# A change to a kernel

A Trainium2 kernel in raw Bass. Each change is traced through the code before it is run; then its result is given, and at the end why.

## The inputs

From the reference program:

~~~python
kernel_name = 'mk_gps_d2_gnn_r64_843e61'
~~~

The reference program's inputs, by name, type and shape:

~~~text
x: float32 [128, 768]
src: int32 [2048]
dst: int32 [2048]
L0_gnn_W1: float32 [768, 6144]
L0_gnn_a_src1: float32 [8, 768]
L0_gnn_a_dst1: float32 [8, 768]
L0_gnn_b1: float32 [6144]
L0_gnn_W2: float32 [6144, 768]
L0_gnn_a_src2: float32 [1, 768]
L0_gnn_a_dst2: float32 [1, 768]
L0_gnn_b2: float32 [768]
L0_mix_Wqkv: float32 [2304, 768]
L0_mix_Wp: float32 [768, 768]
L0_mix_bp: float32 [768]
L0_mix_w_q: float32 [12, 64]
L0_mix_w_k: float32 [12, 64]
L0_ffn_w_router: float32 [8, 768]
L0_ffn_expert_bias: float32 [8]
L0_ffn_Wg: float32 [8, 1536, 768]
L0_ffn_Wu: float32 [8, 1536, 768]
L0_ffn_Wd: float32 [8, 768, 1536]
L0_ffn_sg: float32 [1536, 768]
L0_ffn_su: float32 [1536, 768]
L0_ffn_sd: float32 [768, 1536]
L1_gnn_W1: float32 [768, 256]
L1_gnn_a_src1: float32 [4, 64]
L1_gnn_a_dst1: float32 [4, 64]
L1_gnn_b1: float32 [256]
L1_gnn_W2: float32 [256, 256]
L1_gnn_a_src2: float32 [1, 256]
L1_gnn_a_dst2: float32 [1, 256]
L1_gnn_b2: float32 [256]
L1_gnn_Wm1: float32 [256, 256]
L1_gnn_bm1: float32 [256]
L1_gnn_Wm2: float32 [256, 768]
L1_gnn_bm2: float32 [768]
L1_mix_w_qkv: float32 [768, 2304]
L1_mix_w_proj: float32 [768, 768]
L1_mix_b_proj: float32 [768]
L1_ffn_P: float32 [8, 768, 16]
L1_ffn_C: float32 [8, 64, 16]
L1_ffn_W1: float32 [8, 64, 16, 32]
L1_ffn_b1: float32 [8, 64, 32]
L1_ffn_W2: float32 [8, 64, 32, 16]
L1_ffn_b2: float32 [8, 64, 16]
L1_ffn_G1: float32 [128, 256]
L1_ffn_g1b: float32 [256]
L1_ffn_G2: float32 [256, 768]
L1_ffn_g2b: float32 [768]
~~~

## The kernel

This version passes the check below. Parts that the changes do not touch are left out, as marked.

~~~python
from contextlib import ExitStack
import concourse.bass as bass
from concourse import mybir
P = 128
N = 128
D = 768
KD = D // P
HALF = D // 2
SLOT = 3072
R = 6
S = 3
H0 = 8
FS = 27
FB = 512
QKV0 = 0
TAIL0 = 27
FFN0 = 32
L1 = FFN0 + 3 * FS
NCH = L1 + 12
F32 = mybir.dt.float32
F32R = mybir.dt.float32r
BF16 = mybir.dt.bfloat16
I32 = mybir.dt.int32
U32 = mybir.dt.uint32
ALU = mybir.AluOpType
ACT = mybir.ActivationFunctionType
AX = mybir.AxisListType.X
PC = {}
_at = 0
for _n, _w in (("a1T", 96), ("b1", P), ("wr", 48), ("ebias", 8), ("gb1", 2), ("gb2", 2), ("bm1", 2), ("fg1b", 2)):
    PC[_n] = (_at, _at + _w)
    _at += _w
NSMALL = _at
FP, FB2, FCST = 2048, 2048 + D, 2048 + D + P
FCC, FG1 = 2048, 2560
FW2, FG2 = (2048, 0), 1024
PR0 = 1536
EPS = 1e-5
UNITS = 32
BIG = -1e30
SPREAD = (5, 4, 7)
WHOLE = 3 * D
HALVED = (0, 1, 2, 3, 5, 7)
LO_HALVED = HALVED + (FFN0, FFN0 + 1)
BLOCK = [(j, P * i) for j, n in enumerate((4, 2, 4, 2, 4)) for i in range(n)] + [(1, 0), (1, P)]
def chunk_len(c):
    if c in (4, 6, 8, 30, L1, L1 + 5):
        return 1536
    if c == L1 + 6:
        return FCST + 1
    if c == NCH - 1:
        return 2560
    return SLOT
def landed_at(c):
    return 16 * (c // R + 1)
def build(nc, x_d, src_d, dst_d, stream_d, small_d, wqb_d, wk_d, rows_d, ga_d, brow_d, wsm_d, w13_d, out_d):
    with ExitStack() as ctx:
        def sb(name, shape, dt=F32):
            return ctx.enter_context(nc.sbuf_tensor(name, shape, dt))
        def sem(name):
            return ctx.enter_context(nc.semaphore(name))
        ps = ctx.enter_context(nc.psum_tensor("ps", [P, 8, 512], F32))
        raw = sb("raw", [P, R, SLOT])
        whi = sb("whi", [P, S, SLOT], F32R)
        wlo = sb("wlo", [P, S, SLOT], F32R)
# ... lines 66 to 69 left out
        xres = sb("xres", [P, D])
# ... lines 71 to 75 left out
        iota = sb("iota", [P, P])
# ... lines 77 to 79 left out
        stat = sb("stat", [P, 160])
# ... lines 81 to 88 left out
        gqm = sb("gqm", [P, D])
        def sm(name):
            a, b = PC[name]
            return small[:, a:b]
# ... lines 93 to 97 left out
        bst = stat[:, 24:36]
        mv = stat[:, 36:38]
        rstd = stat[:, 38:39]
        mhalf = stat[:, 39:51]
        comb = stat[:, 51:78]
        veps = stat[:, 78:79]
        mixa = stat[:, 80:92]
        mst = stat[:, 92:96]
        edg = stat[:, 96:128]
        awt = sb("awt", [12, P])
        wkb = gz[:, 384:384 + D]
        zt1, ATs, dg = gz[:, 0:P], gz[:, P:2 * P], gz[:, 2 * P:3 * P]
        hsf = hsb[:].rearrange("p a n -> p (a n)")
        by_t = lambda t: t.bitcast(BF16).rearrange("p (n t) -> p n t", t=8)
        iota16, e16 = by_t(gqm[:, 0:512]), stat[:, 144:160].bitcast(BF16)
        soh = [by_t(hsf[:, 0:512]), by_t(hsf[:, 512:1024])]
        doh = [by_t(hsf[:, 1024:1536]), by_t(yb[:, 0:512])]
        asb = [hsf[:, 0:FB], hsf[:, FB:2 * FB]]
        hhb = [gz[:, 0:FB], gz[:, FB:2 * FB]]
        L1Z, L1D, L1AT = gz[:, 0:512], gz[:, 512:1024], gz[:, 1024:1536]
        gT, gT2 = yb[:, 0:256], yb[:, 256:512]
        fT = yb[:, 512:768]
        xTf = hTs
        a_rows = ((hTs[:], gqm[:]), (pa[:, 0:D], wkb))
        oT5 = qkv[:, D:D + P]
        yT, k2 = hsb[:, 0, :], hsb[:, 1, :]
        wsm = qkv[:, 0:1024]
        zz, zTs = hsb[:, 1, 0:512], gqm[:, 256:384]
        scs, se, ww = ps[:, 4, :], gz[:, 512:1024], gz[:, 1024:1536]
        def part_of(c, a, n):
            return raw[:, c % R, a:a + n]
# ... lines 129 to 136 left out
        w_ab = [whf[:, 2048 * p:2048 * (p + 1)] for p in range(4)]
        z_ab = whf[:, 8192:9216]
        wlf = wlo[:].rearrange("p s c -> p (s c)")
        expand, wTs = wlf[:, 0:2048], wlf[:, 2048:3072]
        tail_h, tail_l = (t[:].rearrange("p b n -> p (b n)")[:, 0:FB] for t in (xTh, xTl))
        cT, fold = eb[:, 0:256], eb[:, 512:576]
        tv, tden = gqm[:, 0:64], gqm[:, 64:72]
        t4 = gqm[:, 128:160]
        landed = [sem(f"landed{i}") for i in range(R)]
        hi_ready = sem("hi_ready")
        lo_ready = sem("lo_ready")
        used = sem("used")
        x_in = sem("x_in")
        first_in = {c: sem(f"first_in{c}") for c in HALVED}
        first_hi = sem("first_hi")
        first_lo = sem("first_lo")
        xf0_ready = sem("xf0_ready")
        cnt_ready = sem("cnt_ready")
        g_out = sem("g_out")
        al_ready = sem("al_ready")
        ffn_out = sem("ffn_out")
        tail_copied = sem("tail_copied")
        tail_ready = sem("tail_ready")
        edges_in = sem("edges_in")
        small_in = sem("small_in")
        wq_in = sem("wq_in")
        wk_in = sem("wk_in")
# ... lines 164 to 169 left out
        consts = sem("consts")
# ... lines 171 to 253 left out
        wcat_ready = sem("wcat_ready")
        wT_out = sem("wT_out")
        wT_copied = [sem("wT_first"), sem("wT_second")]
        c_copied = sem("c_copied")
        f_out = sem("f_out")
        f_gelu = sem("f_gelu")
        hid_out = sem("hid_out")
        gelu_done = sem("gelu_done")
        Y_out = sem("Y_out")
        spread_out = sem("spread_out")
        weighted = sem("weighted")
        def onehot_of(a):
            return (iota16, e16[:, a:a + 8].unsqueeze(1).broadcast_to([P, P, 8]))
        def wait(eng, s, v):
            if not (isinstance(v, int) and v <= 0):
                eng.wait_ge(s, v)
        class Chain:
            def __init__(self, eng, s):
                self.eng, self.s, self.base, self.k = eng, s, 0, 0
            def link(self, ins):
                self.k += 1
                ins.then_inc(self.s, 1)
                self.eng.wait_ge(self.s, self.base + self.k)
        block = ctx.enter_context(nc.Block())
        @block.sync
        def _(sp):
            def load(c, k, land_extra=0):
                n = chunk_len(k)
                sp.dma_start(raw[:, k % R, 0:n], stream_d[c, :, 0:n] if isinstance(c, int)
                             else stream_d[bass.ds(c, 1), :, 0:n].rearrange("a p n -> (a p) n")).then_inc(landed[k % R], 16)
            def load_halves(c):
                a = SLOT // 2
                sp.dma_start(raw[:, c % R, 0:a], stream_d[c, :, 0:a]).then_inc(first_in[c], 16)
                sp.dma_start(raw[:, c % R, a:SLOT], stream_d[c, :, a:SLOT]).then_inc(landed[c % R], 16)
            sp.dma_start(xres[:], x_d).then_inc(x_in, 16)
            load_halves(0)
            load_halves(1)
            sp.dma_start(edg[:, 0:16].bitcast(I32), src_d).then_inc(edges_in, 16)
            sp.dma_start(edg[:, 16:32].bitcast(I32), dst_d).then_inc(edges_in, 16)
            load_halves(2)
            sp.dma_start(pa[:, 0:D], wqb_d).then_inc(wq_in, 16)
            load_halves(3)
            load(4, 4)
            sp.dma_start(small[:], small_d).then_inc(small_in, 16)
            load_halves(5)
            sp.dma_start(wkb, wk_d).then_inc(wk_in, 16)
            sp.dma_start(brow[0:2, :], brow_d[0:2, :]).then_inc(brow_in, 16)
            sp.dma_start(brow[32:34, :], brow_d[2:4, :]).then_inc(brow_in, 16)
            sp.dma_start(brow[64:65, :], brow_d[4:5, :]).then_inc(brow_in, 16)
            def load_rows(h, p):
                at = h - 2 if isinstance(h, int) else bass.ds(h - 2, 1)
                for i in range(2):
                    row = rows_d[at, :, i * D:(i + 1) * D]
                    sp.dma_start(a_rows[p][i], row if isinstance(h, int) else row.rearrange("a p n -> (a p) n")).then_inc(row_in[p], 16)
            for c in range(R, 15):
                if c == 14:
                    sp.wait_ge(al_out, 2)
                    load_rows(2, 0)
                sp.wait_ge(lo_ready, c - R + 1)
                load_halves(c) if c in HALVED else load(c, c)
            with sp.Fori(3, H0 - 1, 2) as h:
                for k in range(R):
# ... lines 316 to 320 left out
                    else:
                        sp.wait_ge(lo_ready, 3 * h + (6 + k - R + 1))
                    load(c, 15 + k)
            for c in range(TAIL0, 34):
# ... lines 325 to 329 left out
                else:
                    sp.wait_ge(lo_ready, c - R + 1)
                load(c, c)
            with sp.Fori(34, L1 - 1, R) as c:
                for k in range(R):
                    sp.wait_ge(lo_ready, c + (k - R + 1))
                    load(c + k, 34 + k)
            for c in range(L1 - 1, L1 + 6):
                if c == L1:
                    sp.wait_ge(xn_ready, 4)
                    sp.dma_start(pa[:, 0:1024], ga_d).then_inc(ga_in, 16)
                    sp.dma_start(wsm, wsm_d).then_inc(wsm_in, 16)
                sp.wait_ge(lo_ready, c - R + 1)
                load(c, c)
            sp.wait_ge(gh_out, 1)
# ... lines 345 to 348 left out
            sp.wait_ge(mlp_out, 1)
            sp.dma_start(w1[3], w13_d).then_inc(w13_in, 16)
            for i, done in enumerate((16, 18)):
                sp.wait_ge(block_out, done)
                load(L1 + 10 + i, L1 + 10 + i)
            for half in range(2):
                sp.wait_ge(x_ready, 1 + half)
                sp.dma_start(out_d[:, half * HALF:(half + 1) * HALF], xres[:, half * HALF:(half + 1) * HALF]).then_inc(out_in, 16)
            sp.wait_ge(out_in, 32)
        @block.gpsimd
        def _(pool):
            ch = Chain(pool, pool_chain)
            nc.gpsimd.iota(iota[:], pattern=[[1, P]], base=0, channel_multiplier=0,
                           allow_small_or_imprecise_dtypes=True).then_inc(consts, 1)
            ch.link(nc.gpsimd.memset(ident[:], 0.0))
            nc.gpsimd.affine_select(out=ident[:], in_=ident[:], compare_op=ALU.not_equal, fill=1.0, base=0,
                                    pattern=[[-1, P]], channel_multiplier=1).then_inc(consts, 1)
            nc.gpsimd.memset(ones[:], 1.0).then_inc(consts, 1)
            ch.link(nc.gpsimd.memset(mhalf, -0.5))
            nc.gpsimd.memset(brow[96:97, :], 0.0).then_inc(consts, 1)
            def rsqrt(n):
                pool.wait_ge(ln_var, n)
                nc.gpsimd.tensor_tensor(rstd, veps, mhalf[:, 0:1], ALU.pow).then_inc(ln_rstd, 1)
            pool.wait_ge(consts, 4)
            rsqrt(1)
            rsqrt(2)
            rsqrt(3)
            pool.wait_ge(ffn_out, 2)
            nc.gpsimd.memset(z_ab.bitcast(F32), 0.0).then_inc(z_cleared, 1)
            for i in range(2):
                pool.wait_ge(squares, i + 1)
                nc.gpsimd.tensor_tensor(stat[:, 112 + 6 * i:118 + 6 * i], stat[:, 100 + 6 * i:106 + 6 * i], mhalf[:, 0:6],
                                        ALU.pow).then_inc(norms_ready, 1)
            rsqrt(4)
        @block.scalar
        def _(act):
            def hi(c, k, land, need=None, n=None):
                n = n or chunk_len(k)
                act.wait_ge(landed[k % R], land)
                need = c - S + 1 if need is None else need
                wait(act, used, need)
                nc.scalar.activation(whi[:, k % S, 0:n], raw[:, k % R, 0:n], ACT.Copy).then_inc(hi_ready, 1)
            def his(c):
                hi(c, c, landed_at(c))
            def copy(out, in_, s):
                nc.scalar.activation(out, in_, ACT.Copy).then_inc(s, 1)
            def xT_hi(n):
                for half in range(2):
                    act.wait_ge(xT_out, 2 * n - 1 + half)
                    copy(xTh[:, 3 * half:3 * half + 3, :].rearrange("p b n -> p (b n)"), ps[:, 2 + half, 0:HALF], xTh_ready)
            def xT_first(n):
                act.wait_ge(xT_out, 2 * n - 1)
                copy(xTf[:, 0:HALF], ps[:, 2, 0:HALF], xf_ready[0])
            def qkv_copy(i, bank):
                act.wait_ge(used, i + 1)
                n = 512 if i < 4 else 256
                copy(qkv[:, 512 * i:512 * i + n], ps[:, bank, 0:n], qkv_copied)
            def mix_softmax(n):
                act.wait_ge(mix_dve, n)
                nc.scalar.activation(awt[:], ps[0:12, 5, 128:256], ACT.Exp, bias=mst[0:12, 1:2], scale=0.125,
                                     accum_out=mst[0:12, 2:3]).then_inc(mix_act, 1)
            def h_copy(h, d, part, s, v):
                act.wait_ge(s, v)
                wait(act, agg_out, h - 1)
                n = 512 if part == 0 else 256
                copy(hsb[:, d, 512 * part:512 * part + n], ps[:, part, 0:n], h_copied)
            def soft_exp(n):
                act.wait_ge(score_ready, n)
                nc.scalar.activation(zt1, zt1, ACT.Exp, bias=nm[:, 0:1]).then_inc(exp_done, 1)
            def AT_copy(n):
                act.wait_ge(AT_out, n)
                copy(ATs, ps[:, 4, 128:256], AT_copied)
            def hT_copy(h):
                act.wait_ge(hT_out, h + 1)
                wait(act, al_out, h)
                copy(hTs[:, 0:512], ps[:, 7, :], hT_copied)
                copy(hTs[:, 512:768], ps[:, 4, 256:512], hT_copied)
            def elu_exp(n):
                act.wait_ge(agg_out, n)
                y = ps[:, 2:4, 0:HALF]
                wait(act, oTl_ready, n - 1)
                nc.scalar.activation(eb[:].rearrange("p (a n) -> p a n", a=2), y, ACT.Exp)
                nc.scalar.activation(yb[:].rearrange("p (a n) -> p a n", a=2), y, ACT.Relu).then_inc(y_ready, 1)
            def o_hi(n, free, s=used, split=True):
                act.wait_ge(elu_ready, n)
                wait(act, s, free)
                if not split:
                    nc.scalar.activation(oTh[:, 0:5 * P], yb[:, 0:5 * P], ACT.Copy, bias=-1.0)
                    nc.scalar.activation(oT5, yb[:, 5 * P:D], ACT.Copy, bias=-1.0).then_inc(oTh_ready, 1)
                else:
                    nc.scalar.activation(oTh[:], yb[:], ACT.Copy, bias=-1.0).then_inc(oTh_ready, 1)
            halves2 = (slice(0, SLOT // 2), slice(SLOT // 2, SLOT))
            def hi_half(c, half):
                if half:
                    act.wait_ge(landed[c % R], landed_at(c))
                else:
                    act.wait_ge(first_in[c], 16)
                    wait(act, used, c - S + 1)
                copy(whi[:, c % S, halves2[half]], raw[:, c % R, halves2[half]], hi_ready if half else first_hi)
            def hi_halves(c):
                hi_half(c, 0)
                hi_half(c, 1)
            hi_half(0, 0)
            xT_hi(1)
            hi_half(0, 1)
            hi_halves(1)
            hi_halves(2)
            qkv_copy(0, 0)
            hi_halves(3)
            qkv_copy(1, 1)
            his(4)
            qkv_copy(2, 2)
            hi_halves(5)
            qkv_copy(3, 3)
            mix_softmax(2)
            his(6)
            hi_half(7, 0)
            qkv_copy(4, 7)
            act.wait_ge(mix_pe, 2)
# ... lines 468 to 477 left out
            h_copy(1, 1, 0, used, 8)
            act.wait_ge(landed[10 % R], landed_at(10))
            nc.scalar.activation(whi[:, 10 % S, halves2[0]], raw[:, 10 % R, halves2[0]], ACT.Copy)
            soft_exp(1)
# ... lines 482 to 531 left out
            def silu(j, d, done):
                act.wait_ge(used, done)
                wait(act, hh_ready, j - 1)
                nc.scalar.activation(asb[d], ps[:, d, :], ACT.Silu).then_inc(silu_done, 1)
            def hT_hi(j, free):
                act.wait_ge(T_out, j + 1)
                act.wait_ge(used, free)
                copy(oTh[:, 0:FB], ps[:, 4, :], hTh_ready)
            silu(0, 0, 33)
            his(35)
            def fstep(j, c, d, k, land, last=False):
                hi(c + 2, k + 2, land(k + 2))
                silu(j, d, c + 1)
                hT_hi(j - 1, c)
                hi(c + 3, k + 3, land(k + 3))
                if not last:
                    hi(c + 4, k + 4, land(k + 4))
# ... lines 549 to 556 left out
            def relu2(out, col, name, s, n):
                act.wait_ge(s, n)
                for b in range(2):
                    nc.scalar.activation(out[:, b * P:(b + 1) * P], ps[:, 7, col + b * P:col + (b + 1) * P], ACT.Relu,
                                         bias=sm(name)[:, b:b + 1]).then_inc(relu_ready, 1)
            def q_square(bank, n, at, done):
                act.wait_ge(block_out, done)
                copy(yT[:, at:at + n], ps[:, bank, 0:n], q_copied)
                nc.scalar.activation(xn[:, at:at + n], ps[:, bank, 0:n], ACT.Square).then_inc(q_squared, 1)
            def k_square(bank, n, at, done):
                act.wait_ge(block_out, done)
                nc.scalar.activation(k2[:, at:at + n], ps[:, bank, 0:n], ACT.Square).then_inc(k_squared, 1)
            def w1_round(p):
                if p < 3:
                    act.wait_ge(landed[(L1 + 6 + p) % R], landed_at(L1 + 6 + p))
                else:
                    act.wait_ge(w13_in, 16)
                copy(w_ab[p], w1[p], w1_rounded)
# ... lines 575 to 618 left out
            def gelu(u, d):
                act.wait_ge(hid_out, u + 1)
                wait(act, Y_out, u - 3)
                nc.scalar.activation(hg[:, 512 * d:512 * d + 512], ps[:, d, :], ACT.Gelu_apprx_tanh).then_inc(gelu_done, 1)
# ... lines 623 to 637 left out
        def _(dve):
            ch = Chain(dve, dve_chain)
            link = ch.link
            V = nc.vector
            def lo(c, k, n=None):
                n = n or chunk_len(k)
                dve.wait_ge(hi_ready, c + 1)
                V.tensor_tensor(wlo[:, k % S, 0:n], raw[:, k % R, 0:n], whi[:, k % S, 0:n].bitcast(F32),
                                ALU.subtract).then_inc(lo_ready, 1)
            def los(c):
                lo(c, c)
            def add_half(half, bank):
                a = slice(half * HALF, (half + 1) * HALF)
                link(V.tensor_tensor(xres[:, a], ps[:, bank, 0:HALF], xres[:, a], ALU.add))
            def stats_half(half):
                return V.bn_stats(bst[:, 6 * half:6 * half + 6], xres[:, half * HALF:(half + 1) * HALF])
            def residual(b0, s, v):
                for half in range(2):
                    dve.wait_ge(s, v + half)
                    add_half(half, b0 + half)
                    ins = stats_half(half)
                link(ins)
            def layernorm(n):
                link(V.bn_aggr(mv, bst))
                V.tensor_scalar(veps, mv[:, 1:2], EPS, None, ALU.add).then_inc(ln_var, 1)
                dve.wait_ge(ln_rstd, n)
                for half in range(2):
                    a = slice(half * HALF, (half + 1) * HALF)
                    V.tensor_scalar(xn[:, a], xres[:, a], mv[:, 0:1], rstd, ALU.subtract, ALU.mult).then_inc(xn_ready, 1)
            def xT_lo(n):
                for half in range(2):
                    dve.wait_ge(xTh_ready, 2 * n - 1 + half)
                    b3 = slice(3 * half, 3 * half + 3)
                    V.tensor_tensor(xTl[:, b3, :].rearrange("p b n -> p (b n)"), ps[:, 2 + half, 0:HALF],
                                    xTh[:, b3, :].bitcast(F32).rearrange("p b n -> p (b n)"),
                                    ALU.subtract).then_inc(xTl_ready, 1)
            def xT_second(n):
                dve.wait_ge(xT_out, 2 * n)
                V.tensor_copy(xTf[:, HALF:D], ps[:, 3, 0:HALF]).then_inc(xf_ready[1], 1)
            def add_bias(n, b0):
                dve.wait_ge(bias_out, n)
                V.tensor_tensor(xres[:].rearrange("p (a n) -> p a n", a=2), ps[:, b0:b0 + 2, 0:HALF],
                                xres[:].rearrange("p (a n) -> p a n", a=2), ALU.add).then_inc(bias_added, 1)
            dve.wait_ge(consts, 1)
            link(V.tensor_copy(iota16, iota[:].unsqueeze(2).broadcast_to([P, P, 8])))
            dve.wait_ge(x_in, 16)
            stats_half(0)
            link(stats_half(1))
            layernorm(1)
            def lo_part(c, half):
                dve.wait_ge(hi_ready, c + 1)
                a = slice(half * (SLOT // 2), (half + 1) * (SLOT // 2))
                return V.tensor_tensor(wlo[:, c % S, a], raw[:, c % R, a], whi[:, c % S, a].bitcast(F32), ALU.subtract)
            def lo_half(c, half):
                if c in HALVED and not half:
                    dve.wait_ge(first_hi, HALVED.index(c) + 1)
                else:
                    dve.wait_ge(hi_ready, c + 1)
                a = slice(half * (SLOT // 2), (half + 1) * (SLOT // 2))
                V.tensor_tensor(wlo[:, c % S, a], raw[:, c % R, a], whi[:, c % S, a].bitcast(F32),
                                ALU.subtract).then_inc(lo_ready if half else first_lo, 1)
            def lo_halves(c):
                lo_half(c, 0)
                lo_half(c, 1)
            lo_half(0, 0)
            xT_lo(1)
            lo_half(0, 1)
            lo_halves(1)
            lo_half(2, 0)
            dve.wait_ge(edges_in, 32)
            dve.wait_ge(consts, 4)
            link(V.tensor_copy(e16, edg.bitcast(I32)))
            for i in range(2):
                V.tensor_tensor(soh[i], *onehot_of(8 * i), ALU.is_equal).then_inc(onehots, 1)
            lo_half(2, 1)
            lo_half(3, 0)
            for i in range(2):
                V.tensor_tensor(doh[i], *onehot_of(16 + 8 * i), ALU.is_equal).then_inc(onehots, 1)
            lo_half(3, 1)
            def head_scores():
                V.tensor_reduce(mixa, xn[:].rearrange("p (h c) -> p h c", c=64), AX, ALU.add).then_inc(mix_dve, 1)
            halves = lambda t: t.rearrange("p (a n) -> p a n", a=2)
            def mix_max(n_pe):
                dve.wait_ge(mix_pe, n_pe)
                link(V.tensor_reduce(mst[0:12, 0:1], ps[0:12, 5, 128:256], AX, ALU.max))
                V.tensor_scalar(mst[0:12, 1:2], mst[0:12, 0:1], -0.125, None, ALU.mult).then_inc(mix_dve, 1)
            def mix_norm(n_act):
                dve.wait_ge(mix_act, n_act)
                link(V.reciprocal(mst[0:12, 3:4], mst[0:12, 2:3]))
                V.tensor_scalar(awt[:], awt[:], mst[0:12, 3:4], None, ALU.mult).then_inc(mix_dve, 1)
            by_head = lambda t: t.rearrange("p (h c) -> p h c", c=64)
            def mix_weigh(n_act, t):
                dve.wait_ge(mix_act, n_act)
                return V.tensor_tensor(by_head(xn[:]), by_head(t), mixa.unsqueeze(2).broadcast_to([P, 12, 64]), ALU.mult)
# ... lines 732 to 759 left out
            link(V.tensor_copy(b1s[:], sm("b1")[0:112, :]))
            V.tensor_tensor(b1s[64:112, :], sm("b1")[64:112, :], b1s[64:112, :].bitcast(F32), ALU.subtract).then_inc(b1_ready, 1)
            def alpha_diag(h):
                dve.wait_ge(al_out, h + 1)
                wait(dve, E_out, h)
                link(V.tensor_copy(al[:, 0:2], ps[:, 4, 0:2]))
                V.tensor_scalar(dg, ident[:], al[:, 0:1], None, ALU.mult).then_inc(diag_ready, 1)
            def alpha_rows(h, d, landed_rows):
                dve.wait_ge(h_copied, 2 * h + 2)
                dve.wait_ge(row_in[d], landed_rows)
                src_row, dst_row = a_rows[d]
                V.scalar_tensor_tensor(xn[:], hsb[:, d, :], 1.0, dst_row, ALU.mult, ALU.mult, accum_out=al[:, 1:2])
                dve.wait_ge(elu_ready, h)
                V.scalar_tensor_tensor(eb[:], hsb[:, d, :], 1.0, src_row, ALU.mult, ALU.mult,
                                       accum_out=al[:, 0:1]).then_inc(row_free, 1)
                dve.wait_ge(row_free, h)
                dve.wait_ge(E_out, h)
                V.tensor_scalar(dg, ident[:], al[:, 0:1], None, ALU.mult).then_inc(diag_ready, 1)
            def scores(n, e_ap, z, ad):
                dve.wait_ge(E_out, n)
                link(V.scalar_tensor_tensor(z, e_ap, ad, cneg[:], ALU.add, ALU.add))
                link(V.scalar_tensor_tensor(z, z, 0.2, z, ALU.mult, ALU.max))
                V.tensor_reduce(nm[:, 0:1], z, AX, ALU.max, negate=True).then_inc(score_ready, 1)
            def weights(n, z):
                dve.wait_ge(exp_done, n)
                link(V.scalar_tensor_tensor(z, z, 1.0, cnt[:], ALU.mult, ALU.mult, accum_out=den[:, 0:1]))
                link(V.reciprocal(rcp[:, 0:1], den[:, 0:1]))
                V.tensor_scalar(z, z, rcp[:, 0:1], None, ALU.mult).then_inc(A_ready, 1)
            def elu(n):
                dve.wait_ge(y_ready, n)
                V.scalar_tensor_tensor(yb[:], eb[:], 1.0, yb[:], ALU.min, ALU.add).then_inc(elu_ready, 1)
            def o_lo(n, split=True):
                w = D if split else 5 * P
                dve.wait_ge(oTh_ready, n)
                V.scalar_tensor_tensor(oTl[:, 0:w], yb[:, 0:w], -1.0, oTh[:, 0:w].bitcast(F32), ALU.add,
                                       ALU.subtract).then_inc(oTl_ready, 1)
            V.memset(al[:, 2:3], 0.0).then_inc(row_free, 1)
            alpha_diag(0)
# ... lines 798 to 800 left out
            weights(1, zt1)
            lo_part(9, 1).then_inc(lo_ready, 1)
            dve.wait_ge(mix_pe, 6)
            dve.wait_ge(qkv_copied, 5)
# ... lines 805 to 810 left out
            def step(h, c, d, k, rows, last=False, split=False):
                lo(c + 2, k + 2, n=WHOLE)
                scores(h, ps[:, 4, P:2 * P], zt1, al[:, 1:2])
                weights(h, zt1)
                lo(c + 3, k + 3)
                if not last:
                    lo(c + 4, k + 4)
                else:
                    V.tensor_tensor(xres[:], xres[:], qkv[:, 0:D], ALU.add)
                elu(h)
                alpha_rows(h, d, rows)
                o_lo(h, split)
# ... lines 823 to 837 left out
            V.tensor_tensor(xTl[:].rearrange("p b n -> p (b n)")[:, 512:768], ps[:, 1, 0:256],
                            xTh[:].rearrange("p b n -> p (b n)")[:, 512:768].bitcast(F32), ALU.subtract).then_inc(mix_dve, 1)
            los(28)
            lo_part(29, 0)
            elu(8)
            lo_part(29, 1).then_inc(lo_ready, 1)
            o_lo(8)
            los(30)
# ... lines 846 to 892 left out
            def hT_lo(j):
                dve.wait_ge(hTh_ready, j + 1)
                V.tensor_tensor(oTl[:, 0:FB], ps[:, 4, :], oTh[:, 0:FB].bitcast(F32), ALU.subtract).then_inc(hTl_ready, 1)
            def hid(j, d, done):
                dve.wait_ge(silu_done, j + 1)
                dve.wait_ge(used, done)
                wait(dve, T_out, j - 1)
                cj = comb[:, j:j + 1] if isinstance(j, int) else stat[:, bass.ds(j + 51, 1)]
                V.scalar_tensor_tensor(hhb[d], asb[d], cj, ps[:, 2 + d, :], ALU.mult, ALU.mult).then_inc(hh_ready, 1)
            hid(0, 0, 34)
            los(35)
            def fstep(j, c, d, k, last=False):
                lo(c + 2, k + 2)
                hT_lo(j - 1)
                lo(c + 3, k + 3)
                hid(j, d, c + 2)
                if not last:
                    lo(c + 4, k + 4)
# ... lines 911 to 915 left out
            dve.wait_ge(tail_copied, 1)
            V.tensor_tensor(tail_l, ps[:, 4, :], tail_h.bitcast(F32), ALU.subtract).then_inc(tail_ready, 1)
            residual(5, ffn_out, 1)
            layernorm(3)
# ... lines 920 to 938 left out
            link(V.scalar_tensor_tensor(L1Z, L1Z, 0.2, L1Z, ALU.mult, ALU.max))
            V.tensor_reduce(nm, b4(L1Z), AX, ALU.max, negate=True).then_inc(score_ready, 1)
            sums = stat[:, 124:136]
            rn = stat[:, 112:124]
# ... lines 943 to 949 left out
            def w1_split(p):
                dve.wait_ge(w1_rounded, p + 1)
                V.scalar_tensor_tensor(w_ab[p], w_ab[p].bitcast(F32), CST, w1[p], ALU.mult, ALU.add).then_inc(w_ab_ready, 1)
            dve.wait_ge(q_squared, 2)
            V.tensor_reduce(stat[:, 100:106], b6(xn[:]), AX, ALU.add).then_inc(squares, 1)
            V.tensor_reduce(sums[:, 0:6], b6(yT), AX, ALU.add)
            dve.wait_ge(gh_copied, 2)
# ... lines 957 to 963 left out
            link(V.scalar_tensor_tensor(z, z, 0.2, z, ALU.mult, ALU.max))
            V.tensor_reduce(nm[:, 0:1], z, AX, ALU.max, negate=True).then_inc(score_ready, 1)
            dve.wait_ge(exp_done, 14)
            link(V.scalar_tensor_tensor(z, z, 1.0, cnt[:], ALU.mult, ALU.mult, accum_out=den[:, 0:1]))
# ... lines 968 to 973 left out
            dve.wait_ge(k_squared, 2)
            V.tensor_reduce(stat[:, 110:112], b6(k2[:, 512:D]), AX, ALU.add).then_inc(squares, 1)
            link(V.tensor_reduce(sums[:, 10:12], b6(ps[:, 3, 0:256]), AX, ALU.add))
            w1_split(0)
# ... lines 978 to 1007 left out
            V.tensor_tensor(zz4[:, :, 1, :], ps[:, 0, 0:P].rearrange("p (s r) -> p s r", r=16), zz4[:, :, 0, :],
                            ALU.subtract).then_inc(zz_ready, 1)
            dve.wait_ge(scores_out, 1)
            for s in range(8):
# ... lines 1012 to 1015 left out
            V.tensor_tensor(t4.rearrange("p (s k) -> p s k", k=4), v3[:, :, 0:4], v3[:, :, 0:1].broadcast_to([P, 8, 4]),
                            ALU.subtract).then_inc(top_ready, 1)
            V.tensor_tensor(by_s(se), by_s(scs), v3[:, :, 0:1].broadcast_to([P, 8, 64]), ALU.subtract).then_inc(se_ready, 1)
            link(V.memset(v3[:, :, 4:8], 3e38))
            for g in range(2):
# ... lines 1021 to 1035 left out
                link(V.tensor_copy(w4[:, :, 0, :].bitcast(F32R), w3))
                V.tensor_tensor(w4[:, :, 1, :], w3, w4[:, :, 0, :], ALU.subtract).then_inc(wcat_ready, 1)
            dve.wait_ge(wT_out, 2)
            V.tensor_copy(wTs[:, 512:1024], ps[:, 7, :]).then_inc(wT_copied[1], 1)
            def weigh_hidden(u, d):
                dve.wait_ge(gelu_done, u + 1)
                dve.wait_ge(spread_out, u + 1)
                b = hg[:, 512 * d:512 * d + 512]
                V.tensor_tensor(b, b, ps[:, SPREAD[u % 3], :], ALU.mult).then_inc(weighted, 1)
            for u in range(UNITS):
                weigh_hidden(u, u % 4)
            for half in range(2):
                dve.wait_ge(F_out, 5 + half)
                a = slice(half * HALF, (half + 1) * HALF)
                V.tensor_tensor(xres[:, a], ps[:, 2 + half, 0:HALF], xres[:, a], ALU.add).then_inc(x_ready, 1)
        @block.tensor
        def _(pe):
            mm = nc.tensor.matmul
            def ready(c):
                pe.wait_ge(lo_ready, c + 1)
            def part3(out, sh, sl, wh, wl, first, last, shared=False):
                mm(out, sh, wh, start=first, stop=False, skip_group_check=shared)
                mm(out, sh, wl, start=False, stop=False, skip_group_check=shared)
                return mm(out, sl, wh, start=False, stop=last, skip_group_check=shared)
            def up(out, k, n, xh, xl):
                for t in range(KD):
                    ins = part3(out, xh[:, t, :], xl[:, t, :], whi[:, k % S, t * n:(t + 1) * n],
                                wlo[:, k % S, t * n:(t + 1) * n], t == 0, t == KD - 1)
                return ins
            def down(banks, k, off, ts, sh, sl, first=False, last=False):
                for i, t in enumerate(ts):
                    for half in range(2):
                        a = off + i * D + half * HALF
                        ins = part3(ps[:, banks[half], 0:HALF], sh[:, t * P:(t + 1) * P], sl[:, t * P:(t + 1) * P],
                                    whi[:, k % S, a:a + HALF], wlo[:, k % S, a:a + HALF],
                                    first and i == 0, last and i == len(ts) - 1)
                return ins
            def transpose6(src, n):
                for half in range(2):
                    pe.wait_ge(xn_ready, 2 * n - 1 + half)
                    for b in range(3 * half, 3 * half + 3):
                        ins = nc.tensor.transpose(ps[:, 2 + half, (b % 3) * P:(b % 3 + 1) * P], src[:, b * P:(b + 1) * P], ident[:])
                    ins.then_inc(xT_out, 1)
            def halves_up(c, n, bank, ln=0, between=None):
                for t in range(KD):
                    if t == 0:
                        pe.wait_ge(first_lo, LO_HALVED.index(c) + 1)
                    elif t == 3:
                        if between:
                            between()
                        ready(c)
                    if ln and t % 3 == 0:
                        pe.wait_ge(xTh_ready, 2 * ln - 1 + t // 3)
                        pe.wait_ge(xTl_ready, 2 * ln - 1 + t // 3)
                    a = slice(t * n, (t + 1) * n)
                    ins = part3(ps[:, bank, 0:n], xTh[:, t, :], xTl[:, t, :], whi[:, c % S, a], wlo[:, c % S, a],
                                t == 0, t == KD - 1)
                ins.then_inc(used, 1)
            def bias(banks, row, n, first=False, last=False):
                pe.wait_ge(brow_in, 48)
                for half in range(2):
                    ins = mm(ps[:, banks[half], 0:HALF], ones[row:row + n, :], brow[row:row + n, half * HALF:(half + 1) * HALF],
                             start=first, stop=last)
                return ins
            ones16 = ones[:].bitcast(BF16)
            def keep_busy(n, bank):
                for _ in range(n):
                    mm(ps[:, bank, 0:256], ones16[:, 0:P], ones16[:, 0:256], start=True, stop=True)
            pe.wait_ge(consts, 4)
            keep_busy(10, 7)
            transpose6(xn, 1)
            keep_busy(9, 7)
            def up_chunk(c, k, n, bank):
                ready(c)
                up(ps[:, bank, 0:n], k, n, xTh, xTl).then_inc(used, 1)
            def to_rows(v):
                pe.wait_ge(mix_dve, v)
                nc.tensor.transpose(ps[0:12, 5, 128:256], mixa, ident[:]).then_inc(mix_pe, 1)
            def to_columns(v):
                pe.wait_ge(mix_dve, v)
                nc.tensor.transpose(ps[:, 5, 256:268], awt[:], ident[0:12, 0:12]).then_inc(mix_pe, 1)
            def total(v):
                pe.wait_ge(mix_dve, v)
                for half in range(2):
                    ins = mm(ps[:, 5 + half, 0:HALF], ones[:], xn[:, half * HALF:(half + 1) * HALF], start=True, stop=True)
                ins.then_inc(mix_pe, 1)
            def src_spread(h, n):
                pe.wait_ge(diag_ready, n)
                mm(ps[:, 4, P:2 * P], ones[:], dg, start=True, stop=True).then_inc(E_out, 1)
            def A_transpose(n):
                pe.wait_ge(A_ready, n)
                nc.tensor.transpose(ps[:, 4, P:2 * P], zt1, ident[:]).then_inc(AT_out, 1)
            def h_transpose(h, d):
                pe.wait_ge(h_copied, 2 * h + 2)
                wait(pe, hT_copied, 2 * h)
                for b in range(4):
                    nc.tensor.transpose(ps[:, 7, b * P:(b + 1) * P], hsb[:, d, b * P:(b + 1) * P], ident[:])
                wait(pe, AT_copied, h)
                for b in range(4, 6):
                    ins = nc.tensor.transpose(ps[:, 4, (b - 2) * P:(b - 1) * P], hsb[:, d, b * P:(b + 1) * P], ident[:])
                ins.then_inc(hT_out, 1)
            def aggregate(h, d):
                pe.wait_ge(AT_copied, h + 1)
                wait(pe, y_ready, h)
                for b in range(KD):
                    out = ps[:, 2 + b // 3, (b % 3) * P:(b % 3 + 1) * P]
                    mm(out, hsb[:, d, b * P:(b + 1) * P], ATs, start=True, stop=False)
                    r = pick[:, 6 * h + b:6 * h + b + 1] if isinstance(h, int) else pick[:, bass.ds(h * 6 + b, 1)]
                    ins = mm(out, b1s[:], r.broadcast_to([112, P]), start=False, stop=True)
                ins.then_inc(agg_out, 1)
            def alphas(h):
                pe.wait_ge(hT_copied, 2 * h + 2)
                for b in range(KD):
                    a = (small[:, 12 * h + 2 * b:12 * h + 2 * b + 2] if isinstance(h, int)
                         else small[:, bass.ds(h * 12 + 2 * b, 2)])
                    ins = mm(ps[:, 4, 0:2], hTs[:, b * P:(b + 1) * P], a, start=b == 0, stop=b == KD - 1)
                ins.then_inc(al_out, 1)
            def zero_start(banks):
                for b in banks:
                    mm(ps[:, b, 508:512], brow[96:97, 0:P], brow[96:97, 0:4], start=True, stop=False)
            halves_up(0, 512, 0, ln=1)
            halves_up(1, 512, 1)
            halves_up(2, 512, 2)
            for i in range(2):
                pe.wait_ge(onehots, 3 + i)
                for t in range(8):
                    ins = mm(ps[:, 4, 0:P], doh[i][:, :, t], soh[i][:, :, t], start=i + t == 0, stop=i + t == 8)
            ins.then_inc(count_out, 1)
            halves_up(3, 512, 3)
            to_rows(1)
            up_chunk(4, 4, 256, 7)
            pe.wait_ge(qkv_copied, 1)
            halves_up(5, 512, 0, between=lambda: to_columns(3))
            total(4)
            pe.wait_ge(qkv_copied, 2)
            up_chunk(6, 6, 256, 1)
            pe.wait_ge(qkv_copied, 5)
            pe.wait_ge(small_in, 16)
            pe.wait_ge(cnt_ready, 1)
# ... lines 1175 to 1228 left out
            def down_half(half, bank, k, off, ts, sh, sl, last=False):
                for i, t in enumerate(ts):
                    a = off + i * D + half * HALF
                    ins = part3(ps[:, bank, 0:HALF], sh[:, t * P:(t + 1) * P], sl[:, t * P:(t + 1) * P],
                                whi[:, k % S, a:a + HALF], wlo[:, k % S, a:a + HALF], False, last and i == len(ts) - 1)
                return ins
            pe.wait_ge(oTl_ready, 8)
            for half in range(2):
# ... lines 1237 to 1243 left out
                ins = down_half(half, 5 + half, 30, 0, (4, 5), oTh, oTl, last=True)
                ins.then_inc(used if half else g_out, 1)
            ready(31)
            down((0, 1), 31, 0, (2, 3), xhf, xlf)
# ... lines 1248 to 1253 left out
            for half in range(2):
                mm(ps[:, half, 0:HALF], ATs, hsb[:, 0, half * HALF:(half + 1) * HALF], start=False, stop=True).then_inc(F_out, 1)
            zero_start((5, 6))
            keep_busy(14, 7)
            transpose6(xn, 2)
            keep_busy(8, 7)
            def T(j, d):
                pe.wait_ge(hh_ready, j + 1)
                wait(pe, hTl_ready, j)
                for b in range(4):
                    ins = nc.tensor.transpose(ps[:, 4, b * P:(b + 1) * P], hhb[d][:, b * P:(b + 1) * P], ident[:])
                ins.then_inc(T_out, 1)
# ... lines 1266 to 1273 left out
            def fstep(j, c, d, k):
                wait(pe, silu_done, j - 1)
                up_chunk(c, k, 512, d)
                T(j - 1, 1 - d)
                up_chunk(c + 1, k + 1, 512, 2 + d)
                ready(c + 2)
                pe.wait_ge(hTl_ready, j)
                down((5, 6), k + 2, 0, (0, 1, 2, 3), oTh, oTl).then_inc(used, 1)
# ... lines 1282 to 1300 left out
            keep_busy(4, 7)
            bias((0, 1), 32, 2, first=True, last=True).then_inc(bias_out, 1)
            keep_busy(12, 7)
            transpose6(xn, 3)
            keep_busy(5, 7)
            def there(c):
                pe.wait_ge(landed[c % R], landed_at(c))
            there(L1)
            for t in range(KD):
# ... lines 1310 to 1313 left out
            def qkv_block(j):
                i = j // 4
                c, n = L1 + 1 + i, 512 if i < 4 else 256
                if j % 4 == 0:
                    there(c)
                for t in range(KD):
                    ins = mm(ps[:, BLOCK[j][0], BLOCK[j][1]:BLOCK[j][1] + P], part_of(c, t * n + (j % 4) * P, P), xTf[:, t * P:(t + 1) * P],
                             start=t == 0, stop=t == KD - 1)
                ins.then_inc(block_out, 1)
# ... lines 1323 to 1325 left out
            pe.wait_ge(diag_ready, 10)
            mm(ps[:, 6, :], ones[:], L1D, start=True, stop=True).then_inc(spread4_out, 1)
            for j in range(2, 7):
                qkv_block(j)
# ... lines 1330 to 1347 left out
            pe.wait_ge(diag_ready, 11)
            mm(ps[:, 6, 0:P], ones[:], L1D[:, 0:P], start=True, stop=True).then_inc(spread4_out, 1)
            qkv_block(10)
            qkv_block(11)
# ... lines 1352 to 1368 left out
            def rows_768(lhs, rhs, first, last):
                for half in range(2):
                    ins = mm(ps[:, 2 + half, 0:HALF], lhs, rhs[:, half * HALF:(half + 1) * HALF], start=first, stop=last)
                return ins
# ... lines 1373 to 1392 left out
            keep_busy(4, 4)
            bias((6, 7), 64, 1, first=True, last=True).then_inc(bias_out, 1)
            keep_busy(16, 4)
            transpose6(xn, 4)
# ... lines 1397 to 1405 left out
            pe.wait_ge(zT_copied, 1)
            mm(ps[:, 4, :], zTs, CB, start=True, stop=True).then_inc(scores_out, 1)
            pe.wait_ge(zz_ready, 1)
            for p in range(4):
# ... lines 1410 to 1412 left out
            def hidden(u):
                wait(pe, gelu_done, u - 3)
                b, g = unit(u)
                for i in range(2):
                    p = 2 * g + i
                    ins = mm(ps[:, u % 4, 256 * i:256 * i + 256], w_ab[p][:, b * P:(b + 1) * P], z_ab[:, 256 * p:256 * p + 256],
                             start=True, stop=True)
                ins.then_inc(hid_out, 1)
            def spread_weights(u):
                wait(pe, weighted, u - 2)
                b, g = unit(u)
                mm(ps[:, SPREAD[u % 3], :], expand[:, b * P:(b + 1) * P], wTs[:, 512 * g:512 * g + 512],
                   start=True, stop=True).then_inc(spread_out, 1)
            def project(u, last=False):
                pe.wait_ge(weighted, u + 1)
                b, g = unit(u)
                for s4 in range(4):
                    at = (16 * s4 + b) * 16
                    ins = mm(ps[32 * s4:32 * s4 + 16, 6, g * P:(g + 1) * P], W2[g][:, at:at + 16],
                             hg[:, 512 * (u % 4) + s4 * P:512 * (u % 4) + (s4 + 1) * P], start=False, stop=last,
                             skip_group_check=True)
                ins.then_inc(Y_out, 1)
# ... lines 1435 to 1479 left out
def kernel(**inputs):
# ... lines 1481 to 1484 left out
    def up(w, c0, n):
        return w[:, c0:c0 + n].reshape(KD, P, n).transpose(1, 0, 2).reshape(P, KD * n)
    def down(w, k0, n):
        return w[k0 * P:(k0 + n) * P].reshape(n, P, D).transpose(1, 0, 2).reshape(P, n * D)
    stream = np.zeros((NCH, P, SLOT), np.float32)
    def put(c, *parts):
        at = 0
        for p in parts:
            stream[c, :, at:at + p.shape[1]] = p
            at += p.shape[1]
        assert at == chunk_len(c)
    def put_qkv(cs, w):
        for i, c in enumerate(cs):
            put(c, up(w, 512 * i, 512 if i < 4 else 256))
# ... lines 1499 to 1570 left out
    aps = [nc.dram_tensor(k, v.shape, mybir.dt.from_np(v.dtype), kind="ExternalInput").ap() for k, v in arrays.items()]
    out = nc.dram_tensor("out_d", (N, D), F32, kind="ExternalOutput").ap()
# ... lines 1573 to 1575 left out
~~~

## The check

Each version is built for the chip and then run in the instruction-level simulator with its race detector on. The run must end, and the outputs must be finite and agree with the reference within bounds. A version can fail by a data race, a semaphore race, a deadlock, NaN or inf, wrong values, a read of memory that it has not written, or a refusal by the build. The simulator fills memory that was never written with NaN and refuses most reads of bytes that still belong to an earlier tile. The race detector takes semaphore waits and drains, with what follows from them, as order. Queue order serves between TensorE's matmuls and transposes, except in the row-tile case below; on another engine it does not order a compute instruction's write after an earlier compute instruction's read, whatever the distance. It also counts as data races, when nothing orders them, two engines on one PSUM bank and 32-partition quadrant, reads included; two matmuls from different row tiles of one tiling mode into one bank and quadrant; and two Pool instructions in which different Q7 cores both read or both write the same 16 partitions, the cores being counted from each operand's start partition. A wait on an engine's compute instruction covers its earlier compute instructions. Most reads of SBUF or PSUM bytes last written under another tensor's name are refused, padding included.

## Change 1, to the kernel above

~~~diff
--- before.py
+++ after.py
@@ -40,7 +40,8 @@
 BIG = -1e30
 SPREAD = (5, 4, 7)
 WHOLE = 3 * D
-HALVED = (0, 1, 2, 3, 5, 7)
+HALVED = (1, 2, 3, 5, 7)
+PIECE = 1024
 LO_HALVED = HALVED + (FFN0, FFN0 + 1)
 BLOCK = [(j, P * i) for j, n in enumerate((4, 2, 4, 2, 4)) for i in range(n)] + [(1, 0), (1, P)]
 def chunk_len(c):
@@ -108,8 +109,7 @@
         wkb = gz[:, 384:384 + D]
         zt1, ATs, dg = gz[:, 0:P], gz[:, P:2 * P], gz[:, 2 * P:3 * P]
         hsf = hsb[:].rearrange("p a n -> p (a n)")
-        by_t = lambda t: t.bitcast(BF16).rearrange("p (n t) -> p n t", t=8)
-        iota16, e16 = by_t(gqm[:, 0:512]), stat[:, 144:160].bitcast(BF16)
+        by_t = lambda t: t.bitcast(BF16).rearrange("p (t n) -> p t n", t=8)
         soh = [by_t(hsf[:, 0:512]), by_t(hsf[:, 512:1024])]
         doh = [by_t(hsf[:, 1024:1536]), by_t(yb[:, 0:512])]
         asb = [hsf[:, 0:FB], hsf[:, FB:2 * FB]]
@@ -146,8 +146,11 @@
         hi_ready = sem("hi_ready")
         lo_ready = sem("lo_ready")
         used = sem("used")
-        x_in = sem("x_in")
+        x_in = [sem("x_in_first"), sem("x_in_second")]
         first_in = {c: sem(f"first_in{c}") for c in HALVED}
+        pieces_in = [sem("pieces_in0"), sem("pieces_in1")]
+        pieces_hi = sem("pieces_hi")
+        pieces_lo = sem("pieces_lo")
         first_hi = sem("first_hi")
         first_lo = sem("first_lo")
         xf0_ready = sem("xf0_ready")
@@ -263,7 +266,7 @@
         spread_out = sem("spread_out")
         weighted = sem("weighted")
         def onehot_of(a):
-            return (iota16, e16[:, a:a + 8].unsqueeze(1).broadcast_to([P, P, 8]))
+            return (iota[:].unsqueeze(1).broadcast_to([P, 8, P]), edg[:, a:a + 8].unsqueeze(2).broadcast_to([P, 8, P]))
         def wait(eng, s, v):
             if not (isinstance(v, int) and v <= 0):
                 eng.wait_ge(s, v)
@@ -285,8 +288,11 @@
                 a = SLOT // 2
                 sp.dma_start(raw[:, c % R, 0:a], stream_d[c, :, 0:a]).then_inc(first_in[c], 16)
                 sp.dma_start(raw[:, c % R, a:SLOT], stream_d[c, :, a:SLOT]).then_inc(landed[c % R], 16)
-            sp.dma_start(xres[:], x_d).then_inc(x_in, 16)
-            load_halves(0)
+            for half in range(2):
+                sp.dma_start(xres[:, half * HALF:(half + 1) * HALF], x_d[:, half * HALF:(half + 1) * HALF]).then_inc(x_in[half], 16)
+            for i in range(3):
+                sp.dma_start(raw[:, 0, i * PIECE:(i + 1) * PIECE], stream_d[0, :, i * PIECE:(i + 1) * PIECE]).then_inc(
+                    pieces_in[i] if i < 2 else landed[0], 16)
             load_halves(1)
             sp.dma_start(edg[:, 0:16].bitcast(I32), src_d).then_inc(edges_in, 16)
             sp.dma_start(edg[:, 16:32].bitcast(I32), dst_d).then_inc(edges_in, 16)
@@ -358,12 +364,12 @@
         @block.gpsimd
         def _(pool):
             ch = Chain(pool, pool_chain)
-            nc.gpsimd.iota(iota[:], pattern=[[1, P]], base=0, channel_multiplier=0,
-                           allow_small_or_imprecise_dtypes=True).then_inc(consts, 1)
             ch.link(nc.gpsimd.memset(ident[:], 0.0))
             nc.gpsimd.affine_select(out=ident[:], in_=ident[:], compare_op=ALU.not_equal, fill=1.0, base=0,
                                     pattern=[[-1, P]], channel_multiplier=1).then_inc(consts, 1)
             nc.gpsimd.memset(ones[:], 1.0).then_inc(consts, 1)
+            nc.gpsimd.iota(iota[:], pattern=[[1, P]], base=0, channel_multiplier=0,
+                           allow_small_or_imprecise_dtypes=True).then_inc(consts, 1)
             ch.link(nc.gpsimd.memset(mhalf, -0.5))
             nc.gpsimd.memset(brow[96:97, :], 0.0).then_inc(consts, 1)
             def rsqrt(n):
@@ -448,9 +454,17 @@
             def hi_halves(c):
                 hi_half(c, 0)
                 hi_half(c, 1)
-            hi_half(0, 0)
+            def hi_piece(i):
+                if i < 2:
+                    act.wait_ge(pieces_in[i], 16)
+                else:
+                    act.wait_ge(landed[0], 16)
+                a = slice(i * PIECE, (i + 1) * PIECE)
+                copy(whi[:, 0, a], raw[:, 0, a], pieces_hi if i < 2 else hi_ready)
+            hi_piece(0)
             xT_hi(1)
-            hi_half(0, 1)
+            hi_piece(1)
+            hi_piece(2)
             hi_halves(1)
             hi_halves(2)
             qkv_copy(0, 0)
@@ -678,10 +692,9 @@
                 dve.wait_ge(bias_out, n)
                 V.tensor_tensor(xres[:].rearrange("p (a n) -> p a n", a=2), ps[:, b0:b0 + 2, 0:HALF],
                                 xres[:].rearrange("p (a n) -> p a n", a=2), ALU.add).then_inc(bias_added, 1)
-            dve.wait_ge(consts, 1)
-            link(V.tensor_copy(iota16, iota[:].unsqueeze(2).broadcast_to([P, P, 8])))
-            dve.wait_ge(x_in, 16)
+            dve.wait_ge(x_in[0], 16)
             stats_half(0)
+            dve.wait_ge(x_in[1], 16)
             link(stats_half(1))
             layernorm(1)
             def lo_part(c, half):
@@ -699,14 +712,23 @@
             def lo_halves(c):
                 lo_half(c, 0)
                 lo_half(c, 1)
-            lo_half(0, 0)
+            def lo_piece(i):
+                if i < 2:
+                    dve.wait_ge(pieces_hi, i + 1)
+                else:
+                    dve.wait_ge(hi_ready, 1)
+                a = slice(i * PIECE, (i + 1) * PIECE)
+                V.tensor_tensor(wlo[:, 0, a], raw[:, 0, a], whi[:, 0, a].bitcast(F32),
+                                ALU.subtract).then_inc(pieces_lo if i < 2 else lo_ready, 1)
+            lo_piece(0)
             xT_lo(1)
-            lo_half(0, 1)
+            lo_piece(1)
+            lo_piece(2)
             lo_halves(1)
             lo_half(2, 0)
             dve.wait_ge(edges_in, 32)
             dve.wait_ge(consts, 4)
-            link(V.tensor_copy(e16, edg.bitcast(I32)))
+            link(V.tensor_copy(edg, edg.bitcast(I32)))
             for i in range(2):
                 V.tensor_tensor(soh[i], *onehot_of(8 * i), ALU.is_equal).then_inc(onehots, 1)
             lo_half(2, 1)
@@ -1078,7 +1100,12 @@
                     ins.then_inc(xT_out, 1)
             def halves_up(c, n, bank, ln=0, between=None):
                 for t in range(KD):
-                    if t == 0:
+                    if c == 0:
+                        if t in (0, 2):
+                            pe.wait_ge(pieces_lo, 1 + t // 2)
+                        elif t == 4:
+                            ready(0)
+                    elif t == 0:
                         pe.wait_ge(first_lo, LO_HALVED.index(c) + 1)
                     elif t == 3:
                         if between:
@@ -1159,7 +1186,7 @@
             for i in range(2):
                 pe.wait_ge(onehots, 3 + i)
                 for t in range(8):
-                    ins = mm(ps[:, 4, 0:P], doh[i][:, :, t], soh[i][:, :, t], start=i + t == 0, stop=i + t == 8)
+                    ins = mm(ps[:, 4, 0:P], doh[i][:, t, :], soh[i][:, t, :], start=i + t == 0, stop=i + t == 8)
             ins.then_inc(count_out, 1)
             halves_up(3, 512, 3)
             to_rows(1)
~~~

### Trace

1. Diff in order.
 - `HALVED` loses 0; `PIECE = 1024` is added; `LO_HALVED` shifts with it.
 - `by_t` becomes t-major; `iota16` (gqm 0:512) and `e16` (stat 144:160) go.
 - `x_in` becomes two semaphores; `pieces_in[0..1]`, `pieces_hi`, `pieces_lo` are new.
 - `onehot_of` reads `iota` and `edg` in fp32.
 - SP: xres is loaded in two halves, chunk 0 in three pieces.
 - Pool: `iota` moves behind the `ones` memset.
 - ACT: `hi_piece(0..2)` replaces `hi_half(0, *)`.
 - DVE: the consts wait of 1 and the iota16 copy go; x waits are split; `lo_piece` replaces `lo_half(0, *)`; `edg` is converted in place.
 - PE: `halves_up` gets a c == 0 branch; count matmuls index `[:, t, :]`.

2. Shifted indices. ACT increments `first_hi` for c = 1, 2, 3, 5, then 7 gives 1, 2, 3, 4, 5. DVE waits on `HALVED.index(c) + 1`: c=1→1, c=3→3, c=5→4, c=7→5. The two match. `first_lo` counts 1, 2, 3, 5, 7, 32, 33 as 1 to 7, and PE waits on `LO_HALVED.index(c) + 1`, for instance c=2→2 and FFN0→6. The calls for 7, 32 and 33 are partly left out: kernel, DVE and PE. Both helpers derive their values from the tuples, so the printed lines agree.

3. Does `c in HALVED` elsewhere lose something for chunk 0? The SP loop starts at R = 6, and `lo_half(0, ...)` is no longer called in the printed code. `first_in[0]` has no remaining printed user; `load_halves` runs for 1, 2, 3, 5 and 7.

4. Chunk 0 pieces. Columns 0:1024, 1024:2048 and 2048:3072 cover SLOT = 3072 exactly. DMA increments are `pieces_in[0]` 16, `pieces_in[1]` 16 and `landed[0]` 16, with one DMA on each of these before its wait. Chunk 6 takes `landed[0]` to 32, and `landed_at(6)` = 32. That count is unchanged. The chunk 6 load waits `lo_ready` 1 before reusing the slot.

5. ACT: `hi_piece(0)` waits `pieces_in[0]`, `hi_piece(1)` waits `pieces_in[1]`, `hi_piece(2)` waits `landed[0]` 16. `pieces_hi` reaches 2 and `hi_ready` reaches 1. The dropped wait on `used` had value 0 - 3 + 1 = -2, which `wait` skips. DVE waits `pieces_hi` 1, 2, then `hi_ready` 1, and gives `pieces_lo` 1, 2, then `lo_ready` 1. Each chunk still contributes one to each main count.

6. PE on chunk 0: n = 512. t=0,1 read 0:1024 after `pieces_lo` 1; t=2,3 read 1024:2048 after `1 + 2 // 2` = 2; t=4,5 read 2048:3072 after `ready(0)`. The xTh/xTl waits at t = 0 and 3 are outside the new if-chain and survive. `between` is None for c = 0, so skipping it loses nothing.

7. Can chunk 3 overwrite slot 0 early? `hi_half(3, 0)` waits `used` 1, incremented on the last matmul of chunk 0. DVE's `lo_half(3, 0)` waits `first_hi` 3, which is exactly that ACT copy. With a stale index of 4 it would have waited on c=5; it uses 3. For raw, chunk 6 waits `lo_ready` 1, whose DVE instruction follows lo pieces 0 and 1, and these follow the ACT reads.

8. Is there a circular wait at the start? ACT's order is piece 0, `xT_hi(1)`, pieces 1 and 2. `xT_hi` needs PE transposes, which need `xn_ready` from DVE's layernorm, issued before `lo_piece(0)`. `lo_piece(0)` needs only `pieces_hi` 1. DVE's `xT_lo` then needs `xTh_ready`. No cycle forms. PSUM banks 2 and 3: chunk 2 writes bank 2 after `first_lo` 2, and chunk 3 bank 3 after `first_lo` 3. Both increments follow `xT_lo` on DVE, which follows ACT's reads.

9. x halves. `stats_half(0)` reads columns 0:384 after `x_in[0]`; the other half follows `x_in[1]`. The link on `stats_half(1)` covers the first bn_stats before `bn_aggr`. Layernorm reads xres after both waits. Any further `x_in` user would be in left-out lines; none is printed.

10. Pool order. `consts` still totals 4: affine_select, ones, iota, brow. DVE waits 4 before the one-hots, so iota is complete. Does the partition-96 brow memset meet iota on a different Q7 core, with nothing between? `ch.link(memset(mhalf))` stands after iota and before brow, and a wait on it covers iota. iota, ident and ones all start at partition 0, so each core keeps its own 16 partitions. The removed `consts` wait of 1 guarded only the iota16 copy.

11. In-place conversion. `tensor_copy(edg, edg.bitcast(I32))` covers stat 96:128 on both sides, after `edges_in` 32. The Trainium skill's warning on the two-port mode concerns partial overlap between output and input; here the addresses coincide element for element, 4 bytes to 4 bytes. The link orders it before the four compares. No printed line writes 96:128 between them: mst ends at 96, and norms use 100:118 much later, past semaphore chains through PE. The bytes stay under `stat`. Integer node ids are exact in fp32.

12. One-hot shapes. 512 fp32 columns are 1024 bf16, viewed [P, 8, 128]. iota broadcast has steps (0, 1), edg (1, 0); both are [P, 8, P]. Element (p, t, n) = (n == edge id), so `doh[i][:, t, :]` against `soh[i][:, t, :]` sums the same 16 edge groups as before. 0/1 values are exact in bf16. Both SBUF inputs start at partition 0, avoiding the two-quadrant hang. Onehots waits 3 and 4 still cover soh 1 and 2. Readers and storage ranges in hsf and yb are unchanged.

13. Dropping iota16 frees gqm until `load_rows(2, 0)` fills all 768 columns; reads of gqm before that are not printed. Semaphores rise by four net; the core has 256, of which some are reserved, and the printed plus omitted declarations are roughly 140.

14. Weighing: no fault follows from the printed lines. The riskiest new access is the fp32 one-hot compare on `iota` and the in-place `edg`; `dve.wait_ge(consts, 4)` and the `link` on the conversion close it. A pass is forecast, with the omitted lines as remaining risk.

Verdict before the run: it passes the check (chance of passing: 92 in 100).

### Result

The version passed the check. It also gave the right result on a Trainium2 chip.

## Why change 1 passed

A near version failed with a semaphore race:

~~~text
SemaphoreRace: DVE (I-822) waits for semaphore $109 x_in >= 16, which can be met by SP (I-52) (incremented it to 16) and also by SP (I-53) (incremented it to 32): on hardware the wait may pass after either.
~~~

From that version to this one:

~~~diff
--- before.py
+++ after.py
@@ -147,7 +147,7 @@
         lo_ready = sem("lo_ready")
         used = sem("used")
-        x_in = sem("x_in")
+        x_in = [sem("x_in_first"), sem("x_in_second")]
         first_in = {c: sem(f"first_in{c}") for c in HALVED}
-        pieces_in = sem("pieces_in")
+        pieces_in = [sem("pieces_in0"), sem("pieces_in1")]
         pieces_hi = sem("pieces_hi")
         pieces_lo = sem("pieces_lo")
@@ -290,8 +290,8 @@
                 sp.dma_start(raw[:, c % R, a:SLOT], stream_d[c, :, a:SLOT]).then_inc(landed[c % R], 16)
             for half in range(2):
-                sp.dma_start(xres[:, half * HALF:(half + 1) * HALF], x_d[:, half * HALF:(half + 1) * HALF]).then_inc(x_in, 16)
+                sp.dma_start(xres[:, half * HALF:(half + 1) * HALF], x_d[:, half * HALF:(half + 1) * HALF]).then_inc(x_in[half], 16)
             for i in range(3):
                 sp.dma_start(raw[:, 0, i * PIECE:(i + 1) * PIECE], stream_d[0, :, i * PIECE:(i + 1) * PIECE]).then_inc(
-                    pieces_in if i < 2 else landed[0], 16)
+                    pieces_in[i] if i < 2 else landed[0], 16)
             load_halves(1)
             sp.dma_start(edg[:, 0:16].bitcast(I32), src_d).then_inc(edges_in, 16)
@@ -457,5 +457,5 @@
             def hi_piece(i):
                 if i < 2:
-                    act.wait_ge(pieces_in, 16 * (i + 1))
+                    act.wait_ge(pieces_in[i], 16)
                 else:
                     act.wait_ge(landed[0], 16)
@@ -693,7 +693,7 @@
                 V.tensor_tensor(xres[:].rearrange("p (a n) -> p a n", a=2), ps[:, b0:b0 + 2, 0:HALF],
                                 xres[:].rearrange("p (a n) -> p a n", a=2), ALU.add).then_inc(bias_added, 1)
-            dve.wait_ge(x_in, 16)
+            dve.wait_ge(x_in[0], 16)
             stats_half(0)
-            dve.wait_ge(x_in, 32)
+            dve.wait_ge(x_in[1], 16)
             link(stats_half(1))
             layernorm(1)
~~~

The easiest place to break is the splitting of one load into several DMAs with a wait between them. The near version put both xres halves on one `x_in`. Its DVE then ran `dve.wait_ge(x_in, 16)` before `stats_half(0)`. The message says that SP (I-52) or SP (I-53) can meet this wait, so the second half's increments could release a read of the first half.

The rule comes from the message. The Trainium skill's DMA page agrees: a DMA's engines finish independently, completion is not FIFO per issuing engine, and two DMAs in flight on one semaphore can fill the count between them. Only the total of 32 would prove that both landed.

Here each half has its own semaphore: `.then_inc(x_in[half], 16)`, with `dve.wait_ge(x_in[0], 16)` and `dve.wait_ge(x_in[1], 16)`. The first two pieces of chunk 0 had the same shape on one `pieces_in`, waited at `16 * (i + 1)`. The message does not name that pair, but its first wait was likely open to the same race. Now `pieces_in[i]` is waited at 16, and the third piece uses `landed[0]`, whose next load is held behind `lo_ready` 1.

`edges_in` may stay shared by two DMAs because its printed wait is for 32, the whole sum.

The trace in hindsight. Step 4 decided it for chunk 0: "with one DMA on each of these before its wait". Step 9 followed the two x waits but did not say why two semaphores are needed, and the last step put the greatest risk on the one-hot compare rather than on the split loads.

Step 11 is false where it says "norms use 100:118". The printed `stat[:, 112 + 6 * i:118 + 6 * i]` reaches 124 at i = 1, and `sums` takes 124:136. These uses come much later, so the conclusion stands.

Steps 2, 9 and 13 leaned on left-out lines, and the "roughly 140" semaphores was a guess. The pass settles that the helper calls, other `x_in` users and the semaphore total raise no failure.

To carry over. When one DMA is split so that compute can start on the first part, check that, for every wait for less than all parts, each increment of its semaphore that the wait does not count is ordered after the wait or after the increments that it counts; where the parts are in flight together with no such order, a shared semaphore serves only a wait for the full sum.
